# A change to a kernel

A Trainium2 kernel in raw Bass. Each change is traced through the code before it is run; then its result is given, and at the end why.

## The inputs

From the reference program:

~~~python
kernel_name = 'mk_adaln_ffn_d1_seqx_r2_54912a'
_drawn_inputs = setup_inputs
def setup_inputs(seed: int=0):
    np.random.seed(seed)
    _w = jnp.asarray
    def _rec_inputs():
        import jax
        import jax.numpy as jnp
        _rk = jax.random.key(seed)
        x = -7.109e-05 + 0.9999 * jax.random.normal(jax.random.fold_in(_rk, 1), (8, 512, 512), jnp.float32)
        _lenS = 512 - jax.random.randint(jax.random.fold_in(_rk, 7), (8,), 0, max(1, 512 // 4) + 1, jnp.int32)
        _lenS2 = 512 - jax.random.randint(jax.random.fold_in(_rk, 8), (8,), 0, max(1, 512 // 4) + 1, jnp.int32)
        cond_512 = 0.0061147 + 1.02565 * jax.random.normal(jax.random.fold_in(_rk, 11), (8, 256), jnp.float32)
        return (x, cond_512)
    x, cond_512 = _rec_inputs()
    def _L0_cond_setup():
        import jax, jax.numpy as jnp
        import numpy as np
        W_DIM = 256
        CLAMP = 256.0
        key = jax.random.key(seed)
        ks = jax.random.split(key, 6)
        B, L, C = (8, 4096, 512)
        return {'x': jax.random.normal(ks[0], (B, L, C), dtype=jnp.float32), 'w': jax.random.normal(ks[1], (B, W_DIM), dtype=jnp.float32), 'weight': jax.random.normal(ks[2], (C, C), dtype=jnp.float32), 'bias': jax.random.normal(ks[3], (C,), dtype=jnp.float32), 'affine_w': jax.random.normal(ks[4], (C, W_DIM), dtype=jnp.float32), 'affine_b': jnp.ones((C,), dtype=jnp.float32)}
    _L0_cond_all = _L0_cond_setup()
    _L0_cond_in = {k: v for k, v in _L0_cond_all.items() if k in ('weight', 'bias', 'affine_w', 'affine_b')}
    del _L0_cond_all
    def _L0_ffn_setup():
        import jax, jax.numpy as jnp
        import numpy as np
        from math import ceil
        CAPACITY_FACTOR = 2.0
        MIN_CAPACITY = 4
        key = jax.random.key(seed)
        ks = jax.random.split(key, 4)
        B, S, D, Di, E = (4, 1024, 512, 2048, 8)
        x = jax.random.normal(ks[0], (B, S, D), dtype=jnp.float32)
        Wr = jax.random.normal(ks[1], (D, E), dtype=jnp.float32) * D ** (-0.5)
        W1 = jax.random.normal(ks[2], (E, D, Di), dtype=jnp.float32) * D ** (-0.5)
        b1 = jnp.zeros((E, Di), dtype=jnp.float32)
        W2 = jax.random.normal(ks[3], (E, Di, D), dtype=jnp.float32) * Di ** (-0.5)
        b2 = jnp.zeros((E, D), dtype=jnp.float32)
        return {'x': x, 'Wr': Wr, 'W1': W1, 'b1': b1, 'W2': W2, 'b2': b2}
    _L0_ffn_all = _L0_ffn_setup()
    _L0_ffn_in = {k: v for k, v in _L0_ffn_all.items() if k in ('Wr', 'W1', 'b1', 'W2', 'b2')}
    del _L0_ffn_all
    return {'x': x, 'cond_512': cond_512, 'L0_cond_weight': _L0_cond_in['weight'], 'L0_cond_bias': _L0_cond_in['bias'], 'L0_cond_affine_w': _L0_cond_in['affine_w'], 'L0_cond_affine_b': _L0_cond_in['affine_b'], 'L0_ffn_Wr': _L0_ffn_in['Wr'], 'L0_ffn_W1': _L0_ffn_in['W1'], 'L0_ffn_b1': _L0_ffn_in['b1'], 'L0_ffn_W2': _L0_ffn_in['W2'], 'L0_ffn_b2': _L0_ffn_in['b2']}
def setup_inputs(seed=0):
    import zlib
    import numpy as np
    out = dict(_drawn_inputs(seed))
    spreads = {'L0_cond_affine_b': (1.0, 0.2), 'L0_ffn_b1': (0.0, 0.272), 'L0_ffn_b2': (0.0, 0.1)}
    factors = {}
    for name, (base, spread) in spreads.items():
        noise = np.random.default_rng([zlib.crc32(name.encode()), seed]).standard_normal(out[name].shape)
        drawn = base * np.exp(spread * noise) if base else spread * noise
        out[name] = jnp.asarray(drawn.astype(out[name].dtype))
    for name, factor in factors.items():
        out[name] = (out[name] * factor).astype(out[name].dtype)
    return out
~~~

## The kernel

This version passes the check below. Parts that the changes do not touch are left out, as marked.

~~~python
import concourse.bass as bass
from concourse import mybir
from contextlib import ExitStack
def adaln_moe_kernel(nc, xT, x, condT, WT, biasT, affWT, affbT, WrT, W1, b1T, W2, b2, out):
    f32 = mybir.dt.float32
    f32r = mybir.dt.float32r
    bf16 = mybir.dt.bfloat16
    i32 = mybir.dt.int32
    u32 = mybir.dt.uint32
    u16 = mybir.dt.uint16
    ALU = mybir.AluOpType
    ACT = mybir.ActivationFunctionType
    AX = mybir.AxisListType
    NB = 8
    NT = 32
    E = 8
    K = 1024
    NU = 2 * E
    NJ = 16
    NBLK = NU * NJ
    CLAMP = 256.0
    y_d = nc.dram_tensor("y_rows", (NT * 128, 1024), u16, kind="Internal").ap()
    ctx = ExitStack()
    with ctx:
        def sb(name, shape, dt):
            return ctx.enter_context(nc.sbuf_tensor(name, shape, dt))
        def sem(name):
            return ctx.enter_context(nc.semaphore(name))
        R = sb("Rraw", [128, NJ, 1024], f32)
        W1S = sb("W1S", [128, 3, 2, 512], f32r)
        W2S = sb("W2S", [128, 3, 2, 512], f32r)
        XT = sb("XT", [128, 2, 2, 4, 512], f32r)
        HS = sb("HS", [128, 3, 2, 512], f32r)
        HF = sb("HF", [128, 2, 512], f32)
        XR = sb("XR", [128, 4, 1024], u16)
        XU = sb("XU", [128, 4, 8, 128], u16)
        XF = sb("XF", [128, 2, 512], f32)
        YH = sb("YH", [128, 4, 512], f32r)
        YL = sb("YL", [128, 4, 512], f32r)
        OB = sb("OB", [128, 4, 512], f32)
        B2 = sb("B2", [128, 2, 512], f32)
        OH = sb("OH", [128, 2, 8, 128], bf16)
        RH = sb("RH", [128, 5, NT, 8], bf16)
        V = sb("V", [128, 5, NT, 8], bf16)
        HM = sb("HM", [128, NT, 8], bf16)
        S = sb("S", [128, NT, E], f32)
        S2 = sb("S2", [128, 256], f32)
        slo = sb("slo", [128, NT, E], i32)
        shi = sb("shi", [128, NT, E], i32)
        ident = sb("ident", [128, 128], f32)
        io128 = sb("io128", [128, 128], f32)
        BO = sb("BO", [128, 128], bf16)
        TRI = sb("TRI", [128, 128], bf16)
        b1 = sb("b1", [128, E * NJ], f32)
        idx = sb("idx", [128, E, 8], u32)
        G = sb("G", [128, E, 8], f32)
        cand = sb("cand", [128, 1], i32)
        clo = sb("clo", [128, 1], i32)
        chi = sb("chi", [128, 1], i32)
        cnt = sb("cnt", [128, 1], bf16)
        r1 = sb("r1", [128, 4], bf16)
        affb = sb("affb", [128, 4], f32)
        biasc = sb("biasc", [128, 4], f32)
        wr = sb("wr", [128, 4, E], f32)
        IR = sb("IR", [128, 128], f32r)
        RW = sb("RW", [128, 4, 2 * E], f32r)
        L1 = sb("L1", [2 * E, 512], f32)
        PS = sb("PS", [2 * E, E], f32)
        BOS = sb("BOS", [128, 128], bf16)
        KR = sb("KR", [1, 128], bf16)
        KC = sb("KC", [1, 2], bf16)
        cT = sb("cT", [128, 2, NB], f32)
# ... lines 73 to 80 left out
        def slot2(s):
            return R[:, s:s + 2, :].rearrange("p s n -> p (s n)").rearrange("p (c n) -> p c n", c=4)
        XB = [slot2(14), slot2(12)]
        YT = [slot2(10), slot2(8)]
        WTraw = slot2(6)
        WSQ = slot2(4)
        AWT = R[:, 2, :].rearrange("p (k n) -> p k n", k=2)
        SC = OB[:, :, :].rearrange("p c n -> p (c n)")
        sg, se, mg, me, junk = (SC[:, 256 * i:256 * i + 256] for i in range(5))
        S2h = SC[:, 1280:1408].bitcast(bf16)
        sa = YH[:, 0, 0:256]
        sbq = YH[:, 1, 0:256]
        sr = R[:, 5, 0:256]
        sr2 = R[:, 5, 256:512]
        XW = XF[:, :, :].rearrange("p a n -> p (a n)")
        taken = [0]
        def early(dims, dt):
            n = 1
            for d in dims:
                n *= d
            words = (n + 1) // 2 if dt == bf16 else n
            v = XW[:, taken[0]:taken[0] + words]
            taken[0] += words
            v = v if dt == f32 else v.bitcast(dt)
            v = v[:, 0:n]
            if len(dims) == 2:
                v = v.rearrange("p (a b) -> p a b", a=dims[0])
            return v
# ... lines 109 to 117 left out
        TT = early([11, 8], i32)
        C0 = early([8], i32)
        CN = early([8, 8], i32)
# ... lines 121 to 124 left out
        sw0 = early([2, NT], f32)
        sl0 = early([NT], i32)
        ON = early([128], bf16)
        OS = early([128], bf16)
        DT = early([128], bf16)
        ones = sb("ones", [1, 128], bf16)
        kmag = sb("kmag", [1, 2, 128], bf16)
        Jt = sb("Jt", [128, 128], i32)
        BBt = ctx.enter_context(nc.psum_tensor("BBt", [128, 4, 512], f32))
        Pt = ctx.enter_context(nc.psum_tensor("Pt", [128, 4, 512], f32))
        BB = [BBt[:, i, :] for i in range(4)]
        TB, IB = Pt[:, 0, :], Pt[:, 1, :]
        AB = [Pt[:, 2, :], Pt[:, 3, :]]
        YP = [R[:, 4:6, :].rearrange("p s n -> p (s n)").bitcast(u16).rearrange("p (t k n) -> p t k n", t=4, k=8),
              XU[:, :, :, :]]
        def planes(b, h, c):
            return YP[b % 2][:, :, 4 * h + c, :]
        def words(b, c):
            return YT[b % 2][:, c, :].bitcast(u16).rearrange("p (t n h) -> p t n h", t=4, h=2)
        def wt(hl, c):
            return W1S[:, c, hl, :] if c < 3 else W2S[:, 0, hl, :]
        def halves(n):
            return XF[:, n % 2, :].bitcast(u16).rearrange("p (n h) -> p n h", h=2)
        def onehot(e, q):
            if e == 0 and q >= 2:
                return HF[:, q - 2, :].bitcast(bf16).rearrange("p (k n) -> p k n", k=8)
            return OH[:, q % 2, :, :]
        def x_block(u, t):
            return 10 + t if u == 1 else 6 + 2 * t
        def asf(ap):
            return ap.bitcast(f32)
        s_c = {n: sem(f"s_c_{n}") for n in ("aff", "small", "bias", "b1")}
        s_wt = [sem(f"s_wt{c}") for c in range(4)]
        s_x0 = [sem(f"s_x0{c}") for c in range(4)]
        s_x = [sem(f"s_x{i}") for i in range(2)]
        s_id = sem("s_id")
        s_cst = sem("s_cst")
        s_sp = sem("s_sp")
        s_sty = sem("s_sty")
        s_wsq = sem("s_wsq")
        s_dp = sem("s_dp")
# ... lines 166 to 188 left out
        s_xt = [sem(f"s_xt{i}") for i in range(4)]
# ... lines 190 to 196 left out
        s_cnt = sem("s_cnt")
# ... lines 198 to 207 left out
        s_v = sem("s_v")
# ... lines 209 to 233 left out
        def _(eng):
# ... lines 235 to 244 left out
            def load_w(e, j):
                eng.dma_start(R[:, j, 0:512], W1[e, j]).then_inc(s_raw[j], 16)
                eng.dma_start(R[:, j, 512:1024], W2[e, j]).then_inc(s_raw[j], 16)
            def load_b2(e):
                eng.dma_start(B2[:, e % 2, :], b2[e:e + 1, :].broadcast_to([128, 512])).then_inc(s_b2[e % 2], 16)
            load_w(0, 0)
            load_w(0, 1)
            load_b2(0)
            load_b2(1)
            def y_rows(b):
                eng.wait_ge(s_pu, 4 * (b + 1))
                eng.wait_ge(s_pl, 4 * (b + 1))
                for t in range(4):
                    if b:
                        eng.wait_ge(s_yd[t], 16 * b)
                    eng.dma_start_transpose(XR[:, t, :].rearrange("p (k n) -> p k n", k=8),
                                            YP[b % 2][:, t, :, :].rearrange("p k n -> p (k n)")).then_inc(s_rt[t], 16)
            def y_store(b):
                for t in range(4):
                    n = 4 * b + t
                    eng.wait_ge(s_rt[t], 16 * (b + 1))
                    eng.dma_start(y_d[128 * n:128 * n + 128, :], XR[:, t, :]).then_inc(s_yd[t], 16)
# ... lines 267 to 283 left out
            def transposes(u):
                for t in range(4):
                    n = 4 * (u - 1) + t
                    eng.wait_ge(s_gat[t], 16 * (u + 1))
                    if u:
                        eng.wait_ge(s_it, n + 1)
                        eng.wait_ge(s_il, n + 1)
                    eng.dma_start_transpose(XU[:, t, :, :], XR[:, t, :]).then_inc(s_xt[t], 16)
            transposes(0)
            for j in range(3, 6):
# ... lines 294 to 310 left out
        def _(eng):
            eng.memset(ident[:, :], 0.0).then_inc(s_p, 1)
            eng.wait_ge(s_p, 1)
            eng.affine_select(out=ident[:, :], in_=ident[:, :], compare_op=ALU.not_equal, fill=1.0,
                              base=0, pattern=[[-1, 128]], channel_multiplier=1).then_inc(s_id, 1)
            eng.memset(gtab[:, :], 0.0).then_inc(s_cst, 1)
            eng.iota(io128[:, :], pattern=[[1, 128]], base=0, channel_multiplier=0,
                     allow_small_or_imprecise_dtypes=True).then_inc(s_cst, 1)
            eng.iota(Jt[:, :], pattern=[[1, 128]], base=128, channel_multiplier=-1).then_inc(s_cst, 1)
            eng.iota(V[:, 0, :, :], pattern=[[0, 256]], base=0, channel_multiplier=1,
                     allow_small_or_imprecise_dtypes=True).then_inc(s_cst, 1)
            eng.iota(V[:, 1, :, :], pattern=[[128, NT], [0, 8]], base=0, channel_multiplier=0,
                     allow_small_or_imprecise_dtypes=True).then_inc(s_cst, 1)
            eng.memset(PS[:, :], 0.0).then_inc(s_p, 1)
            eng.wait_ge(s_p, 2)
# ... lines 326 to 328 left out
            eng.affine_select(out=PS[:, :], in_=PS[:, :], compare_op=ALU.not_equal, fill=1.0,
                              base=-E, pattern=[[-1, E]], channel_multiplier=1).then_inc(s_cst, 1)
            eng.memset(KR[:, :], 2.0 ** 64).then_inc(s_cst, 1)
            eng.memset(KC[:, 0:1], -float(K)).then_inc(s_cst, 1)
            eng.memset(ones[:, :], 1.0).then_inc(s_cst, 1)
            eng.memset(ON[:, :], 1.0).then_inc(s_cst, 1)
# ... lines 335 to 337 left out
            eng.memset(kmag[:, 1, :], -1.0).then_inc(s_cst, 1)
            eng.memset(KC[:, 1:2], 0.5).then_inc(s_cst, 1)
            Sf = S[:, :, :].rearrange("p t e -> p (t e)")
            Vf = [V[:, i, :, :].rearrange("p t e -> p (t e)") for i in range(5)]
# ... lines 342 to 355 left out
            eng.tensor_tensor(RH[:, :, :, :], V[:, :, :, 0:1].broadcast_to([128, 5, NT, 8]),
                              HM[:, None, :, :].broadcast_to([128, 5, NT, 8]), ALU.mult).then_inc(s_R, 1)
            def gather(u):
                eng.wait_ge(s_idx, u // 2 + 1)
                for t in range(4):
                    c = 4 * (u % 2) + t
                    if u:
                        eng.wait_ge(s_xt[t], 16 * u)
                    eng.indirect_dma_start(
                        XR[:, t, :], None, y_d[:, :],
                        bass.IndirectOffsetOnAxis(idx[:, u // 2, c:c + 1], 0),
                        bounds_check=NT * 128 - 1, oob_is_err=True).then_inc(s_gat[t], 16)
            def scatter(u):
                if u == 0:
# ... lines 370 to 372 left out
                for t in range(4):
                    c = 4 * (u % 2) + t
                    eng.wait_ge(s_ob, 4 * u + t + 1)
                    eng.indirect_dma_start(
                        out[:, :], bass.IndirectOffsetOnAxis(idx[:, u // 2, c:c + 1], 0),
                        OB[:, t, :], None,
                        bounds_check=NT * 128 - 1, oob_is_err=True,
                        compute_op=ALU.add).then_inc(s_sc, 16)
            for i in range(4):
                eng.wait_ge(s_yd[i], 16 * 8)
# ... lines 383 to 391 left out
        def _(eng):
            def xm_hi(b, cs):
                eng.wait_ge(s_x[b % 2], 16 * ((b + 1) // 2))
                if b >= 2:
                    eng.wait_ge(s_cp, 4 * (b - 1))
                for c in cs:
                    eng.activation(XT[:, b % 2, 0, c, :], XB[b % 2][:, c, :], ACT.Copy,
                                   scale=sty[:, c, b:b + 1]).then_inc(s_xmh, 1)
            def evac(b, o):
                eng.wait_ge(s_cp, 4 * b + o + 1)
                if b >= 2:
                    eng.wait_ge(s_yl, 4 * (b - 1))
                eng.activation(YT[b % 2][:, o, :], BB[o][:, :], ACT.Identity,
                               scale=dco[:, o, b:b + 1], bias=biasc[:, o:o + 1]).then_inc(s_ce, 1)
            def y_hi(b, c):
                if b and c == 0:
                    eng.wait_ge(s_rp, b)
                eng.wait_ge(s_cl, 4 * b + c + 1)
                eng.activation(YH[:, c, :], YT[b % 2][:, c, :], ACT.Copy).then_inc(s_yh, 1)
            def upper(b, c):
                if b >= 2 and c == 0:
                    for t in range(4):
                        eng.wait_ge(s_rt[t], 16 * (b - 1))
                eng.wait_ge(s_cl, 4 * b + c + 1)
                eng.activation(planes(b, 0, c), words(b, c)[:, :, :, 1], ACT.Copy).then_inc(s_pu, 1)
            def l1(b):
                eng.wait_ge(s_rp, b + 1)
                if b:
                    eng.wait_ge(s_lt, b)
                eng.activation(L1[:, :], (TB, IB)[b % 2][0:2 * E, :], ACT.Copy).then_inc(s_l1, 1)
            def exps(b):
                eng.wait_ge(s_lg, b + 1)
                eng.activation(ex[:, :, :], lg[:, :, :], ACT.Exp).then_inc(s_ex, 1)
# ... lines 425 to 434 left out
            eng.activation(RW[:, :, 0:E], wr[:, :, :], ACT.Copy).then_inc(s_wr, 1)
            eng.wait_ge(s_id, 1)
            eng.activation(IR[:, :], ident[:, :], ACT.Copy).then_inc(s_idr, 1)
            eng.wait_ge(s_dvv, 1)
            eng.activation(dsq[:, :, :], dv[:, :, :], ACT.Sqrt).then_inc(s_dsq, 1)
# ... lines 440 to 468 left out
            def w1_hi(i):
                j = i % NJ
                eng.wait_ge(s_raw[j], 32 * (i // 32 + 1))
                if i >= 3:
                    eng.wait_ge(s_A, i - 2)
                elif i < 3:
                    eng.wait_ge(s_cp, 4 * NB)
                eng.activation(W1S[:, i % 3, 0, :], R[:, j, 0:512], ACT.Copy).then_inc(s_w1h, 1)
            def w2_hi(i):
                j = i % NJ
                eng.wait_ge(s_raw[j], 32 * (i // 32 + 1))
                if i >= 3:
                    eng.wait_ge(s_B, i - 2)
                eng.activation(W2S[:, i % 3, 0, :], R[:, j, 512:1024], ACT.Copy).then_inc(s_w2h, 1)
            def x_upper(u, t):
                n = 4 * u + t
                eng.wait_ge(s_xt[t], 16 * (u + 1))
                if n >= 2:
                    eng.wait_ge(s_xl, n - 1)
                eng.activation(halves(n)[:, :, 1], XU[:, t, 0:4, :].rearrange("p c n -> p (c n)"),
                               ACT.Copy).then_inc(s_it, 1)
            def x_hi(u, t):
                n = 4 * u + t
                eng.wait_ge(s_it, n + 1)
                eng.wait_ge(s_il, n + 1)
                if u >= 2:
                    eng.wait_ge(s_A, NJ * (u - 1))
                eng.activation(XT[:, u % 2, 0, :, 128 * t:128 * t + 128],
                               XF[:, n % 2, :].rearrange("p (c n) -> p c n", c=4), ACT.Copy).then_inc(s_xh, 1)
# ... lines 498 to 504 left out
            for i in range(NBLK):
# ... lines 506 to 514 left out
                eng.activation(HF[:, i % 2, :], AB[i % 2][:, :], ACT.Gelu, bias=bias)
                eng.activation(HS[:, i % 3, 0, :], AB[i % 2][:, :], ACT.Gelu, bias=bias).then_inc(s_g, 1)
                u, j = i // NJ, i % NJ
                for t in range(4):
# ... lines 519 to 524 left out
        def _(eng):
            chain = [0]
            def link(ins):
                chain[0] += 1
                ins.then_inc(s_v, 1)
                eng.wait_ge(s_v, chain[0])
            eng.wait_ge(s_c["aff"], 48)
            def style(c):
                eng.wait_ge(s_sp, c + 1)
                eng.scalar_tensor_tensor(sty[:, c, :], (TB, IB, *AB)[c][:, 0:8], 1.0 / 16.0,
                                         affb[:, c:c + 1].broadcast_to([128, NB]), ALU.mult, ALU.add).then_inc(s_sty, 1)
            def xm_lo_chunk(b, c):
                eng.wait_ge(s_xmh, 4 * b + c + 1)
                eng.scalar_tensor_tensor(XT[:, b % 2, 1, c, :], XB[b % 2][:, c, :], sty[:, c, b:b + 1],
                                         asf(XT[:, b % 2, 0, c, :]), ALU.mult, ALU.subtract).then_inc(s_xml, 1)
# ... lines 540 to 553 left out
            def xm_lo(b, cs):
                eng.wait_ge(s_x[b % 2], 16 * ((b + 1) // 2))
                for c in cs:
                    xm_lo_chunk(b, c)
# ... lines 558 to 573 left out
            eng.tensor_scalar(dv[:, :, :], TB[:, 0:32].rearrange("p (c b) -> p c b", c=4), 1e-8, None,
                              ALU.add).then_inc(s_dvv, 1)
            eng.wait_ge(s_dsq, 1)
            link(eng.reciprocal(dr[:, :, :], dsq[:, :, :]))
# ... lines 578 to 581 left out
            def clip(b, o):
                eng.wait_ge(s_ce, 4 * b + o + 1)
                yv = YT[b % 2][:, o, :]
                eng.tensor_scalar(yv, yv, -CLAMP, CLAMP, ALU.max, ALU.min).then_inc(s_cl, 1)
            def y_lo(b, c):
                eng.wait_ge(s_yh, 4 * b + c + 1)
                eng.tensor_tensor(YL[:, c, :], YT[b % 2][:, c, :], asf(YH[:, c, :]),
                                  ALU.subtract).then_inc(s_yl, 1)
            def lower(b, c):
                if b >= 2 and c == 0:
                    for t in range(4):
                        eng.wait_ge(s_rt[t], 16 * (b - 1))
                eng.wait_ge(s_cl, 4 * b + c + 1)
                eng.tensor_copy(planes(b, 1, c), words(b, c)[:, :, :, 0]).then_inc(s_pl, 1)
            def softmax(q):
# ... lines 597 to 606 left out
                eng.tensor_tensor(S[:, 4 * q:4 * q + 4, :], ex[:, :, :],
                                  rs[:, :, None].broadcast_to([128, 4, E]), ALU.mult).then_inc(s_S, 1)
            for b in range(NB):
                clip(b, 0)
# ... lines 611 to 634 left out
            C0f, CNf = C0[:, :].bitcast(f32), CN[:, :, :].bitcast(f32)
            link(eng.tensor_copy(C0[:, :], TT[:, 0, :]))
            for m in range(10):
                link(eng.tensor_tensor(ge0[:, :, :], S0[:, None, :].broadcast_to([128, 7, NT]),
                                       C0f[:, 1:8, None].broadcast_to([128, 7, NT]), ALU.is_ge))
                with nc.allow_low_precision(reason="counts up to 32 are exact"):
                    eng.tensor_reduce(cnt0[:, :], ge0[:, :, :], AX.X, ALU.add).then_inc(s_cnt0, 1)
                eng.tensor_tensor(CN[:, :, :], C0[:, :, None].broadcast_to([128, 8, 8]),
                                  TT[:, m + 1:m + 2, :].broadcast_to([128, 8, 8]), ALU.bitwise_or).then_inc(s_v, 1)
                chain[0] += 1
                eng.wait_ge(s_pc0, m + 1)
                eng.wait_ge(s_v, chain[0])
                link(eng.tensor_tensor(CNf[:, 1:8, :], (IB, AB[0])[m % 2][:, 0:7, None].broadcast_to([128, 7, 8]),
                                       CNf[:, 1:8, :], ALU.min))
                link(eng.tensor_reduce(C0f, CNf.rearrange("p i j -> p j i"), AX.X, ALU.max))
            eng.tensor_scalar(mge[:, 0, :], S0, C0f[:, 0:1], None, ALU.is_gt)
            eng.tensor_scalar(mge[:, 1, :], S0, C0f[:, 0:1], None, ALU.is_equal).then_inc(s_m0, 1)
            eng.wait_ge(s_rk0, 1)
            tot, rk = AB[1][:, 0:2 * NT], AB[1][:, 2 * NT:4 * NT]
            link(eng.tensor_tensor_scan(sc0[:, :], tot, sw0.rearrange("p k t -> p (k t)"), 0.0, ALU.add, ALU.add))
            link(eng.tensor_tensor(sw0[:, :, :].rearrange("p k t -> p (k t)"), sc0[:, :], rk, ALU.add))
            link(eng.tensor_tensor(sw0[:, :, :], sw0[:, :, :], mge[:, :, :], ALU.mult))
            link(eng.scalar_tensor_tensor(sl0[:, :], sw0[:, 0, :], -1.0, sw0[:, 1, :], ALU.add, ALU.add))
            eng.tensor_scalar(slo0[:, :], sl0[:, :], 127, None, ALU.bitwise_and)
            link(eng.tensor_scalar(shi0[:, :], sl0[:, :], 7, None, ALU.arith_shift_right))
            def prepare():
                eng.memset(cand[:, :], 1 << 29)
                eng.wait_ge(s_s2t, 1)
                link(eng.tensor_copy(S2[:, :], TB[:, 0:256]))
                link(eng.tensor_copy(S2h.bitcast(u16), S2[:, :].bitcast(u16)[:, 1::2]))
            def count(n):
                bit = 29 - n
                src, dst = (S2h, junk[:, 0:128].bitcast(bf16)) if bit >= 16 else (S2[:, :], junk)
                eng.tensor_scalar(dst, src, cand[:, :].bitcast(f32), None, ALU.is_ge, ALU.add,
                                  accum_out=cnt[:, :]).then_inc(s_cnt, 1)
                half = (1 << (bit - 1)) if bit else 0
                eng.tensor_scalar(clo[:, :], cand[:, :], 1 << bit, half, ALU.bitwise_xor, ALU.bitwise_or)
                eng.tensor_scalar(chi[:, :], cand[:, :], half, None, ALU.bitwise_or).then_inc(s_v, 1)
                chain[0] += 1
            def select(n):
                eng.wait_ge(s_pc, n + 1)
                eng.wait_ge(s_v, chain[0])
                link(eng.tensor_scalar(cand[:, :].bitcast(f32), (IB, TB)[n % 2][:, 0:1], clo[:, :].bitcast(f32),
                                       chi[:, :].bitcast(f32), ALU.max, ALU.min))
            thr = cand[:, :].bitcast(f32)
            def ranks():
                for h in range(2):
                    q = slice(128 * h, 128 * h + 128)
                    eng.tensor_scalar(mg[:, q], S2[:, q], thr, None, ALU.is_gt, ALU.add, accum_out=r1[:, h:h + 1])
                    last = eng.tensor_scalar(me[:, q], S2[:, q], thr, None, ALU.is_equal, ALU.add,
                                             accum_out=r1[:, 2 + h:3 + h])
                last.then_inc(s_rr, 1)
                eng.wait_ge(s_rr, 1)
                for h in range(2):
                    q = slice(128 * h, 128 * h + 128)
                    eng.tensor_tensor_scan(sg[:, q], mg[:, q], mg[:, q], 0.0, ALU.add, ALU.max)
                    last = eng.tensor_tensor_scan(se[:, q], me[:, q], me[:, q], 0.0, ALU.add, ALU.max)
                link(last)
            def offsets():
                eng.wait_ge(s_off, 1)
                for h in range(2):
                    q = slice(128 * h, 128 * h + 128)
                    eng.scalar_tensor_tensor(sa[:, q], sg[:, q], IB[:, h:h + 1], mg[:, q], ALU.add, ALU.mult)
                    eng.scalar_tensor_tensor(sbq[:, q], se[:, q], IB[:, 2 + h:3 + h], me[:, q],
                                             ALU.add, ALU.mult).then_inc(s_slot, 1)
            def slots():
                eng.wait_ge(s_slt, 1)
                bits = TB[:, 0:256].bitcast(i32)
                eng.tensor_scalar(slo[:, :, :].rearrange("p t e -> p (t e)"), bits, 127, None, ALU.bitwise_and)
                link(eng.tensor_scalar(shi[:, :, :].rearrange("p t e -> p (t e)"), bits, 0x7FFFFF, 7,
                                       ALU.bitwise_and, ALU.arith_shift_right))
            def search_1(i):
                if 2 <= i <= 14:
                    select(2 * i - 1)
                    count(2 * i)
                if i == 15:
                    select(29)
                    ranks()
                if i == 16:
                    slots()
            def search_2(i):
                if 2 <= i <= 14:
                    select(2 * i)
                    count(2 * i + 1)
                if i == 15:
                    offsets()
            def build_rhs(e):
                if e:
                    eng.wait_ge(s_im, 4 * e)
                hi = shi[:, :, e:e + 1] if e else shi0[:, :, None]
                eng.tensor_tensor(HM[:, :, :], hi.broadcast_to([128, NT, 8]),
                                  io128[:, None, 0:8].broadcast_to([128, NT, 8]), ALU.is_equal).then_inc(s_hm, 1)
                if e == 0:
                    return
                eng.wait_ge(s_hm, e + 1)
                eng.tensor_tensor(RH[:, :, :, :], V[:, :, :, e:e + 1].broadcast_to([128, 5, NT, 8]),
                                  HM[:, None, :, :].broadcast_to([128, 5, NT, 8]), ALU.mult).then_inc(s_R, 1)
            def build_oh(e, q):
                n = 4 * e + q
                if n >= 4:
                    eng.wait_ge(s_im, n - 1)
                eng.tensor_tensor(onehot(e, q),
                                  (slo[:, 8 * q:8 * q + 8, e:e + 1] if e else
                                   slo0[:, 8 * q:8 * q + 8, None]).broadcast_to([128, 8, 128]),
                                  io128[:, None, :].broadcast_to([128, 8, 128]), ALU.is_equal).then_inc(s_oh, 1)
            def finish_idx(e):
                eng.wait_ge(s_im, 4 * e + 4)
                v = IB[:, 0:40].rearrange("p (v h) -> p h v", v=5)
                with nc.allow_low_precision(reason="token numbers below 4096 are exact"):
                    eng.tensor_reduce(idx[:, e, :], v[:, :, 0:2], AX.X, ALU.add).then_inc(s_idx, 1)
                eng.tensor_reduce(G[:, e, :], v[:, :, 2:5], AX.X, ALU.add).then_inc(s_imc, 1)
            build_rhs(0)
            for q in range(4):
                build_oh(0, q)
            finish_idx(0)
            def w1_lo(i):
                eng.wait_ge(s_w1h, i + 1)
                eng.tensor_tensor(W1S[:, i % 3, 1, :], R[:, i % NJ, 0:512], asf(W1S[:, i % 3, 0, :]),
                                  ALU.subtract).then_inc(s_w1l, 1)
            def w2_lo(i):
                eng.wait_ge(s_w2h, i + 1)
                eng.tensor_tensor(W2S[:, i % 3, 1, :], R[:, i % NJ, 512:1024], asf(W2S[:, i % 3, 0, :]),
                                  ALU.subtract).then_inc(s_w2l, 1)
            def x_lower(u, t):
                n = 4 * u + t
                eng.wait_ge(s_xt[t], 16 * (u + 1))
                if n >= 2:
                    eng.wait_ge(s_xh, n - 1)
                    eng.wait_ge(s_xl, n - 1)
                eng.tensor_copy(halves(n)[:, :, 0], XU[:, t, 4:8, :].rearrange("p c n -> p (c n)")).then_inc(s_il, 1)
            def x_lo(u, t):
                n = 4 * u + t
                eng.wait_ge(s_xh, n + 1)
                q = slice(128 * t, 128 * t + 128)
                eng.tensor_tensor(XT[:, u % 2, 1, :, q], XF[:, n % 2, :].rearrange("p (c n) -> p c n", c=4),
                                  asf(XT[:, u % 2, 0, :, q]), ALU.subtract).then_inc(s_xl, 1)
            def evac_add(u):
                e = u // 2
                eng.wait_ge(s_b2[e % 2], 16 * (e // 2 + 1))
                if u:
                    eng.wait_ge(s_sc, 64 * u)
                for t in range(4):
                    if t < 3:
                        eng.wait_ge(s_Bt, 3 * u + t + 1)
                    else:
                        eng.wait_ge(s_B, NJ * (u + 1))
                    eng.tensor_tensor(OB[:, t, :], BB[t][:, :], B2[:, e % 2, :], ALU.add).then_inc(s_ev, 1)
                    if u == NU - 1:
                        evac_mul(u, t)
            def evac_mul(u, t):
                e = u // 2
                eng.wait_ge(s_imc, e + 1)
                c = 4 * (u % 2) + t
                eng.wait_ge(s_ev, 4 * u + t + 1)
                eng.tensor_scalar(OB[:, t, :], OB[:, t, :], G[:, e, c:c + 1], None, ALU.mult).then_inc(s_ob, 1)
            w1_lo(0)
            w1_lo(1)
            prepare()
            count(0)
            for n in range(1, 4):
                select(n - 1)
                count(n)
            for t in range(4):
                x_lower(0, t)
                x_lo(0, t)
            for i in range(NBLK + 2):
                if i + 2 < NBLK:
                    w1_lo(i + 2)
                search_1(i)
                if i < NBLK:
                    w2_lo(i)
                    eng.wait_ge(s_g, i + 1)
                    eng.tensor_tensor(HS[:, i % 3, 1, :], HF[:, i % 2, :], asf(HS[:, i % 3, 0, :]),
                                      ALU.subtract).then_inc(s_hl, 1)
                search_2(i)
                u, j = i // NJ, i % NJ
                if u >= 1 and j == 1:
                    evac_add(u - 1)
                if u >= 1 and j == 2 and i < NBLK:
                    for t in range(4):
                        evac_mul(u - 1, t)
                for t in range(4):
                    if u + 1 < NU and j == x_block(u, t) + 1:
                        x_lo(u + 1, t)
                for t in range(4):
                    if u + 1 < NU and j == x_block(u, t):
                        x_lower(u + 1, t)
                if u == 1:
                    if j == 0:
                        build_rhs(1)
                    if 3 <= j <= 6:
                        build_oh(1, j - 3)
                    if j == 8:
                        finish_idx(1)
                if u % 2 == 0 and 0 < u < NU - 2:
                    e = u // 2 + 1
                    if j == 3:
                        build_rhs(e)
                    if j in (3, 5, 7, 9):
                        build_oh(e, (j - 3) // 2)
                    if j == 13:
                        finish_idx(e)
        @block.tensor
        def _(eng):
            mm = nc.tensor.matmul
            eng.wait_ge(s_c["aff"], 48)
            for c in range(4):
                for k in range(2):
                    last = mm((TB, IB, *AB)[c][:, 0:8], AWT[:, k, 128 * c:128 * c + 128], cT[:, k, :],
                              start=(k == 0), stop=(k == 1))
                last.then_inc(s_sp, 1)
            def demod(n):
                o, c = n // 4, n % 4
                if n == 0:
                    eng.wait_ge(s_wsq, 1)
                    eng.wait_ge(s_sty, 5)
                mm(TB[:, 8 * o:8 * o + 8], WSQ[:, c, 128 * o:128 * o + 128], sty2[:, c, :],
                   start=(c == 0), stop=(c == 3)).then_inc(s_dp, 1)
            def cond(b, o, cs):
                if b and cs[0] == 0:
                    eng.wait_ge(s_ce, 4 * (b - 1) + o + 1)
                for c in cs:
                    if o == 0:
                        eng.wait_ge(s_xmh, 4 * b + c + 1)
                        eng.wait_ge(s_xml, 4 * b + c + 1)
                    for n, (a, d) in enumerate(((0, 0), (0, 1), (1, 0))):
                        last = mm(BB[o][:, :], wt(a, c)[:, 128 * o:128 * o + 128], XT[:, b % 2, d, c, :],
                                  start=(c == 0 and n == 0), stop=(c == 3 and n == 2))
                if cs[-1] == 3:
                    last.then_inc(s_cp, 1)
# ... lines 865 to 891 left out
            def router_t(b):
                if b == 0:
                    eng.wait_ge(s_cst, 15)
                if b >= 2:
                    eng.wait_ge(s_lg, b - 1)
                eng.wait_ge(s_l1, b + 1)
                for t in range(4):
                    last = mm(AB[b % 2][:, E * t:E * t + E], L1[:, 128 * t:128 * t + 128], PS[:, :],
                              start=True, stop=True)
                last.then_inc(s_lt, 1)
            cond0()
# ... lines 903 to 911 left out
            for m in range(10):
                pc = (IB, AB[0])[m % 2][:, 0:7]
                for i in range(2):
                    mm(pc, KR[:, :], KC[:, i:i + 1].broadcast_to([1, 7]), start=(i == 0), stop=False)
                eng.wait_ge(s_cnt0, m + 1)
                mm(pc, OS[:, :], cnt0[:, :], start=False, stop=True).then_inc(s_pc0, 1)
            eng.wait_ge(s_m0, 1)
            mk = mge[:, :, :].rearrange("p k t -> p (k t)")
            mm(AB[1][:, 0:2 * NT], ON[:, :], mk, start=True, stop=True)
            mm(AB[1][:, 2 * NT:4 * NT], DT[:, :], mk, start=True, stop=True).then_inc(s_rk0, 1)
            def to_rows():
                for h in range(2):
                    last = nc.tensor.transpose(TB[:, 128 * h:128 * h + 128],
                                               S[:, 16 * h:16 * h + 16, :].rearrange("p t e -> p (t e)"),
                                               ident[:, :])
                last.then_inc(s_s2t, 1)
            def count(n):
                if n == 0:
                    eng.wait_ge(s_imc, 1)
                pc = (IB, TB)[n % 2][:, 0:1]
                for i in range(2):
                    mm(pc, KR[:, :], KC[:, i:i + 1], start=(i == 0), stop=False)
                eng.wait_ge(s_cnt, n + 1)
                mm(pc, BOS[:, :], cnt[:, :], start=False, stop=True).then_inc(s_pc, 1)
            def offsets():
                eng.wait_ge(s_rr, 1)
                mm(IB[:, 0:4], TRI[:, :], r1[:, 0:4], start=True, stop=False)
                mm(IB[:, 1:4:2], BO[:, :], r1[:, 0:4:2], start=False, stop=False)
                mm(IB[:, 2:4], BO[:, :], r1[:, 0:1].broadcast_to([128, 2]), start=False, stop=False)
                mm(IB[:, 2:4], BO[:, :], r1[:, 1:2].broadcast_to([128, 2]), start=False, stop=True).then_inc(s_off, 1)
            def slots():
                for h in range(2):
                    for n in range(2):
                        mm(TB[:, 128 * h:128 * h + 128], ones[:, :], kmag[:, n, :], start=(n == 0), stop=False)
                    eng.wait_ge(s_slot, h + 1)
                    for n, v in enumerate((sa, sbq)):
                        last = mm(TB[:, 128 * h:128 * h + 128], v[:, 128 * h:128 * h + 128], IR[:, :],
                                  start=False, stop=(n == 1))
                last.then_inc(s_slt, 1)
            def search_1(i):
                if 2 <= i <= 14:
                    count(2 * i)
                if i == 15:
                    offsets()
            def search_2(i):
                if 2 <= i <= 14:
                    count(2 * i + 1)
                if i == 15:
                    slots()
            def lists(e, q):
                if q == 0:
                    eng.wait_ge(s_R, e + 1)
                    if e:
                        eng.wait_ge(s_imc, e)
                eng.wait_ge(s_oh, 4 * e + q + 1)
                for k in range(8):
                    t = 8 * q + k
                    last = mm(IB[:, 0:40].rearrange("p (v h) -> p v h", v=5), onehot(e, q)[:, k, :],
                              RH[:, :, t, :], start=(t == 0), stop=(t == NT - 1))
                last.then_inc(s_im, 1)
            def A(i):
                u = i // NJ
                if i % NJ == 0:
                    eng.wait_ge(s_xh, 4 * u + 4)
                    eng.wait_ge(s_xl, 4 * u + 4)
                if i >= 2:
                    eng.wait_ge(s_g, i - 1)
                eng.wait_ge(s_w1h, i + 1)
                eng.wait_ge(s_w1l, i + 1)
                for c in range(4):
                    for n, (a, d) in enumerate(((0, 0), (0, 1), (1, 0))):
                        last = mm(AB[i % 2][:, :], W1S[:, i % 3, a, 128 * c:128 * c + 128], XT[:, u % 2, d, c, :],
                                  start=(c == 0 and n == 0), stop=(c == 3 and n == 2))
                last.then_inc(s_A, 1)
            def A_pair(i, t):
                eng.wait_ge(s_xh, t + 2)
                eng.wait_ge(s_w1h, i + 1)
                eng.wait_ge(s_w1l, i + 1)
                q = slice(128 * t, 128 * t + 256)
                order = [(c, a, 0) for c in range(4) for a in range(2)] + [(c, 0, 1) for c in range(4)]
                for n, (c, a, d) in enumerate(order):
                    if n == 8:
                        eng.wait_ge(s_xl, t + 2)
                    last = mm(AB[i][:, q], W1S[:, i, a, 128 * c:128 * c + 128], XT[:, 0, d, c, q],
                              start=(n == 0), stop=(n == 11))
                if t == 2:
                    last.then_inc(s_A, 1)
            def B_last():
                for i in (NBLK - 2, NBLK - 1):
                    eng.wait_ge(s_w2h, i + 1)
                    eng.wait_ge(s_w2l, i + 1)
                    eng.wait_ge(s_g, i + 1)
                    eng.wait_ge(s_hl, i + 1)
                for t in range(4):
                    for i in (NBLK - 2, NBLK - 1):
                        for n, (a, d) in enumerate(((0, 0), (0, 1), (1, 0))):
                            last = mm(BB[t][:, :], HS[:, i % 3, a, 128 * t:128 * t + 128], W2S[:, i % 3, d, :],
                                      start=False, stop=(i == NBLK - 1 and n == 2))
                    if t < 3:
                        last.then_inc(s_Bt, 1)
                last.then_inc(s_B, 2)
            def B(i):
                u, j = i // NJ, i % NJ
                eng.wait_ge(s_w2h, i + 1)
                eng.wait_ge(s_w2l, i + 1)
                eng.wait_ge(s_g, i + 1)
                eng.wait_ge(s_hl, i + 1)
                for t in range(4):
                    if j == 0 and u:
                        eng.wait_ge(s_ev, 4 * (u - 1) + t + 1)
                    for n, (a, d) in enumerate(((0, 0), (0, 1), (1, 0))):
                        last = mm(BB[t][:, :], HS[:, i % 3, a, 128 * t:128 * t + 128], W2S[:, i % 3, d, :],
                                  start=(j == 0 and n == 0), stop=(j == NJ - 1 and n == 2))
                    if j == NJ - 1 and t < 3:
                        last.then_inc(s_Bt, 1)
                last.then_inc(s_B, 1)
            for q in range(4):
                lists(0, q)
            to_rows()
            for n in range(4):
                count(n)
            for t in (0, 2):
                A_pair(0, t)
                A_pair(1, t)
            for i in range(2, NBLK + 1):
                if i < NBLK:
                    A(i)
                search_1(i)
                u, j = i // NJ, i % NJ
                if u % 2 == 0 and 0 < u < NU - 2 and j in (5, 7, 9, 11):
                    lists(u // 2 + 1, (j - 5) // 2)
                if u == 1 and 4 <= j <= 7:
                    lists(1, j - 4)
                if i == NBLK:
                    B_last()
                else:
                    B(i - 2)
                search_2(i)
_OUT = (8, 512, 512)
def kernel(x, cond_512, L0_cond_weight, L0_cond_bias, L0_cond_affine_w, L0_cond_affine_b, L0_ffn_Wr,
           L0_ffn_W1, L0_ffn_b1, L0_ffn_W2, L0_ffn_b2):
    import numpy as np
    import concourse.bacc as bacc
    from concourse import mybir
    from concourse.bass_utils import run_bass_kernel_spmd
    def chunks(a, n):
        a = np.asarray(a)
        return np.ascontiguousarray(a.reshape(n, 128, -1).transpose(1, 0, 2))
    x = np.asarray(x)
    arrays = {
        "xT": np.ascontiguousarray(x.reshape(8, 512, 4, 128).transpose(0, 3, 2, 1)),
        "x": np.ascontiguousarray(x.reshape(4096, 512)),
        "condT": chunks(np.asarray(cond_512).T, 2),
        "WT": chunks(np.asarray(L0_cond_weight).T, 4),
        "biasT": np.ascontiguousarray(np.asarray(L0_cond_bias).reshape(4, 128).T),
        "affWT": chunks(np.asarray(L0_cond_affine_w).T, 2),
        "affbT": np.ascontiguousarray(np.asarray(L0_cond_affine_b).reshape(4, 128).T),
        "WrT": chunks(L0_ffn_Wr, 4),
        "W1": np.ascontiguousarray(
            np.asarray(L0_ffn_W1).reshape(8, 4, 128, 16, 128).transpose(0, 3, 2, 1, 4)).reshape(8, 16, 128, 512),
        "b1T": np.ascontiguousarray(np.asarray(L0_ffn_b1).reshape(8, 16, 128).transpose(2, 0, 1)).reshape(128, 128),
        "W2": np.ascontiguousarray(np.asarray(L0_ffn_W2).reshape(8, 16, 128, 512)),
        "b2": np.ascontiguousarray(np.asarray(L0_ffn_b2)),
    }
    nc = bacc.Bacc("TRN2", target_bir_lowering=False, num_devices=1)
    f32 = mybir.dt.float32
    args = {n: nc.dram_tensor(f"in_{n}", a.shape, f32, kind="ExternalInput").ap() for n, a in arrays.items()}
    out = nc.dram_tensor("out_0", (4096, 512), f32, kind="ExternalOutput").ap()
    adaln_moe_kernel(nc, out=out, **args)
    r = run_bass_kernel_spmd(nc, [{f"in_{n}": a for n, a in arrays.items()}], core_ids=[0])
    return r.results[0]["out_0"].reshape(_OUT)
~~~

## The check

Each version is built for the chip and then run in the instruction-level simulator with its race detector on. The run must end, and the outputs must be finite and agree with the reference within bounds. A version can fail by a data race, a semaphore race, a deadlock, NaN or inf, wrong values, a read of memory that it has not written, or a refusal by the build. The simulator fills memory that was never written with NaN and refuses most reads of bytes that still belong to an earlier tile.

## Change 1, to the kernel above

~~~diff
--- before.py
+++ after.py
@@ -54,10 +54,9 @@
         b1 = sb("b1", [128, E * NJ], f32)
         idx = sb("idx", [128, E, 8], u32)
         G = sb("G", [128, E, 8], f32)
-        cand = sb("cand", [128, 1], i32)
-        clo = sb("clo", [128, 1], i32)
-        chi = sb("chi", [128, 1], i32)
-        cnt = sb("cnt", [128, 1], bf16)
+        cand = sb("cand", [128, 4], i32)
+        cnext = sb("cnext", [128, 4, 4], i32)
+        cnt = sb("cnt", [128, 3], bf16)
         r1 = sb("r1", [128, 4], bf16)
         affb = sb("affb", [128, 4], f32)
         biasc = sb("biasc", [128, 4], f32)
@@ -150,7 +149,7 @@
                 return HF[:, q - 2, :].bitcast(bf16).rearrange("p (k n) -> p k n", k=8)
             return OH[:, q % 2, :, :]
         def x_block(u, t):
-            return 10 + t if u == 1 else 6 + 2 * t
+            return (11, 12, 12, 13)[t] if u == 1 else 6 + 2 * t
         def asf(ap):
             return ap.bitcast(f32)
         s_c = {n: sem(f"s_c_{n}") for n in ("aff", "small", "bias", "b1")}
@@ -657,26 +656,31 @@
             link(eng.scalar_tensor_tensor(sl0[:, :], sw0[:, 0, :], -1.0, sw0[:, 1, :], ALU.add, ALU.add))
             eng.tensor_scalar(slo0[:, :], sl0[:, :], 127, None, ALU.bitwise_and)
             link(eng.tensor_scalar(shi0[:, :], sl0[:, :], 7, None, ALU.arith_shift_right))
+            candf, cnextf = cand[:, :].bitcast(f32), cnext[:, :, :].bitcast(f32)
             def prepare():
-                eng.memset(cand[:, :], 1 << 29)
+                for k in range(4):
+                    eng.memset(cand[:, k:k + 1], k << 28)
                 eng.wait_ge(s_s2t, 1)
                 link(eng.tensor_copy(S2[:, :], TB[:, 0:256]))
                 link(eng.tensor_copy(S2h.bitcast(u16), S2[:, :].bitcast(u16)[:, 1::2]))
             def count(n):
-                bit = 29 - n
-                src, dst = (S2h, junk[:, 0:128].bitcast(bf16)) if bit >= 16 else (S2[:, :], junk)
-                eng.tensor_scalar(dst, src, cand[:, :].bitcast(f32), None, ALU.is_ge, ALU.add,
-                                  accum_out=cnt[:, :]).then_inc(s_cnt, 1)
-                half = (1 << (bit - 1)) if bit else 0
-                eng.tensor_scalar(clo[:, :], cand[:, :], 1 << bit, half, ALU.bitwise_xor, ALU.bitwise_or)
-                eng.tensor_scalar(chi[:, :], cand[:, :], half, None, ALU.bitwise_or).then_inc(s_v, 1)
+                step = 1 << (28 - 2 * n)
+                src, dst = (S2h, junk[:, 0:128].bitcast(bf16)) if step >= 1 << 16 else (S2[:, :], junk)
+                for k in range(1, 4):
+                    last = eng.tensor_scalar(dst, src, candf[:, k:k + 1], None, ALU.is_ge, ALU.add,
+                                             accum_out=cnt[:, k - 1:k])
+                last.then_inc(s_cnt, 1)
+                for k in range(4):
+                    last = eng.tensor_scalar(cnext[:, :, k], cand[:, :], k * (step >> 2), None, ALU.bitwise_or)
+                last.then_inc(s_v, 1)
                 chain[0] += 1
             def select(n):
                 eng.wait_ge(s_pc, n + 1)
                 eng.wait_ge(s_v, chain[0])
-                link(eng.tensor_scalar(cand[:, :].bitcast(f32), (IB, TB)[n % 2][:, 0:1], clo[:, :].bitcast(f32),
-                                       chi[:, :].bitcast(f32), ALU.max, ALU.min))
-            thr = cand[:, :].bitcast(f32)
+                link(eng.tensor_tensor(cnextf[:, 1:4, :], (IB, TB)[n % 2][:, 0:3, None].broadcast_to([128, 3, 4]),
+                                       cnextf[:, 1:4, :], ALU.min))
+                link(eng.tensor_reduce(candf, cnextf.rearrange("p i j -> p j i"), AX.X, ALU.max))
+            thr = candf[:, 0:1]
             def ranks():
                 for h in range(2):
                     q = slice(128 * h, 128 * h + 128)
@@ -703,21 +707,17 @@
                 eng.tensor_scalar(slo[:, :, :].rearrange("p t e -> p (t e)"), bits, 127, None, ALU.bitwise_and)
                 link(eng.tensor_scalar(shi[:, :, :].rearrange("p t e -> p (t e)"), bits, 0x7FFFFF, 7,
                                        ALU.bitwise_and, ALU.arith_shift_right))
-            def search_1(i):
+            def search(i):
                 if 2 <= i <= 14:
-                    select(2 * i - 1)
-                    count(2 * i)
+                    select(i - 1)
+                    count(i)
                 if i == 15:
-                    select(29)
+                    select(14)
                     ranks()
                 if i == 16:
+                    offsets()
+                if i == 17:
                     slots()
-            def search_2(i):
-                if 2 <= i <= 14:
-                    select(2 * i)
-                    count(2 * i + 1)
-                if i == 15:
-                    offsets()
             def build_rhs(e):
                 if e:
                     eng.wait_ge(s_im, 4 * e)
@@ -791,22 +791,20 @@
             w1_lo(1)
             prepare()
             count(0)
-            for n in range(1, 4):
-                select(n - 1)
-                count(n)
+            select(0)
+            count(1)
             for t in range(4):
                 x_lower(0, t)
                 x_lo(0, t)
             for i in range(NBLK + 2):
                 if i + 2 < NBLK:
                     w1_lo(i + 2)
-                search_1(i)
                 if i < NBLK:
                     w2_lo(i)
                     eng.wait_ge(s_g, i + 1)
                     eng.tensor_tensor(HS[:, i % 3, 1, :], HF[:, i % 2, :], asf(HS[:, i % 3, 0, :]),
                                       ALU.subtract).then_inc(s_hl, 1)
-                search_2(i)
+                search(i)
                 u, j = i // NJ, i % NJ
                 if u >= 1 and j == 1:
                     evac_add(u - 1)
@@ -820,11 +818,11 @@
                     if u + 1 < NU and j == x_block(u, t):
                         x_lower(u + 1, t)
                 if u == 1:
-                    if j == 0:
+                    if j == 3:
                         build_rhs(1)
-                    if 3 <= j <= 6:
-                        build_oh(1, j - 3)
-                    if j == 8:
+                    if 4 <= j <= 7:
+                        build_oh(1, j - 4)
+                    if j == 9:
                         finish_idx(1)
                 if u % 2 == 0 and 0 < u < NU - 2:
                     e = u // 2 + 1
@@ -837,6 +835,9 @@
         @block.tensor
         def _(eng):
             mm = nc.tensor.matmul
+            eng.wait_ge(s_id, 1)
+            for n in range(7):
+                mm(BB[0][:, 0:128], ident[:, :], ident[:, :], start=True, stop=True)
             eng.wait_ge(s_c["aff"], 48)
             for c in range(4):
                 for k in range(2):
@@ -928,9 +929,9 @@
             def count(n):
                 if n == 0:
                     eng.wait_ge(s_imc, 1)
-                pc = (IB, TB)[n % 2][:, 0:1]
+                pc = (IB, TB)[n % 2][:, 0:3]
                 for i in range(2):
-                    mm(pc, KR[:, :], KC[:, i:i + 1], start=(i == 0), stop=False)
+                    mm(pc, KR[:, :], KC[:, i:i + 1].broadcast_to([1, 3]), start=(i == 0), stop=False)
                 eng.wait_ge(s_cnt, n + 1)
                 mm(pc, BOS[:, :], cnt[:, :], start=False, stop=True).then_inc(s_pc, 1)
             def offsets():
@@ -948,15 +949,12 @@
                         last = mm(TB[:, 128 * h:128 * h + 128], v[:, 128 * h:128 * h + 128], IR[:, :],
                                   start=False, stop=(n == 1))
                 last.then_inc(s_slt, 1)
-            def search_1(i):
-                if 2 <= i <= 14:
-                    count(2 * i)
-                if i == 15:
+            def search(i):
+                if 3 <= i <= 15:
+                    count(i - 1)
+                if i == 16:
                     offsets()
-            def search_2(i):
-                if 2 <= i <= 14:
-                    count(2 * i + 1)
-                if i == 15:
+                if i == 17:
                     slots()
             def lists(e, q):
                 if q == 0:
@@ -1028,25 +1026,27 @@
             for q in range(4):
                 lists(0, q)
             to_rows()
-            for n in range(4):
+            for n in range(2):
                 count(n)
+            eng.wait_ge(s_xt[0], 16)
+            for n in range(8):
+                mm(AB[0][:, :], IR[:, :], YH[:, n % 4, :], start=True, stop=True)
             for t in (0, 2):
                 A_pair(0, t)
                 A_pair(1, t)
             for i in range(2, NBLK + 1):
                 if i < NBLK:
                     A(i)
-                search_1(i)
+                search(i)
                 u, j = i // NJ, i % NJ
                 if u % 2 == 0 and 0 < u < NU - 2 and j in (5, 7, 9, 11):
                     lists(u // 2 + 1, (j - 5) // 2)
-                if u == 1 and 4 <= j <= 7:
-                    lists(1, j - 4)
+                if u == 1 and 5 <= j <= 8:
+                    lists(1, j - 5)
                 if i == NBLK:
                     B_last()
                 else:
                     B(i - 2)
-                search_2(i)
 _OUT = (8, 512, 512)
 def kernel(x, cond_512, L0_cond_weight, L0_cond_bias, L0_cond_affine_w, L0_cond_affine_b, L0_ffn_Wr,
            L0_ffn_W1, L0_ffn_b1, L0_ffn_W2, L0_ffn_b2):
~~~

### Trace

1. The hunks, in order.
- H1: `cand` [128,4], `cnext` [128,4,4] and `cnt` [128,3] replace `cand`, `clo`, `chi`, `cnt`.
- H2: `x_block(1,t)` becomes 11, 12, 12, 13; XU, XF, `s_xt`, `s_it`, `s_il`, `s_xh`, `s_xl`.
- H3: VectorE `prepare`, `count`, `select`: radix-4 search, 15 rounds; `junk`, `cnt`, IB/TB[:,0:3], `s_cnt`, `s_pc`, `s_v`.
- H4: VectorE `search`: `ranks` at i=15, `offsets` 16, `slots` 17.
- H5: prologue `count(0)`, `select(0)`, `count(1)`; `search(i)` after the HS step.
- H6: `build_rhs(1)` at j=3, `build_oh(1,·)` j=4..7, `finish_idx(1)` j=9.
- H7: seven matmuls of `ident` into BB[0][:,0:128].
- H8: TensorE `count` writes three columns.
- H9: TensorE `search`: `count(i-1)` at i=3..15, `offsets` 16, `slots` 17.
- H10: eight matmuls IR×YH into AB[0]; `lists(1,·)` at j=5..8.

2. Search arithmetic. n=0: step 2^28, candidates 0..3 × 2^28, sub-step 2^26. n=6: step 2^16, bf16 source, low 16 bits of the candidates zero. n=7: step 2^14, fp32 source. n=14: step 1, `step >> 2` = 0, so `cnext[:, i, k]` = `cand[:, i]`. The PSUM value is a large multiple of (count − 1024 + 0.5), with KR = 2^64; the scale of BOS is set in lines left out. `min` keeps row i where the count suffices and makes it negative otherwise. Row 0 is untouched, so `max` over i picks the largest passing row. Bits 29..0 are all decided and column 0 holds the threshold. All patterns stay below 2^30, so none is NaN.

3. Operands. `3 << 28` = 805306368 fits i32; the largest immediate, 3·2^26, likewise. `select` has one PSUM input, fp32 views on both sides. The matmul into `pc` has `cnt` [128,3] as moving operand and `KC` broadcast to [1,3]. H10 uses IR and YH, both f32r, N=512, one bank. All legal.

4. First reads. `cand` is set by four memsets on disjoint columns, followed by two `link` calls before `count(0)`. `cnext` is written whole in `count` (four disjoint columns k), and `select` waits `s_v >= chain[0]`. `cand` is rewritten by the linked reduce only after that same wait. YH is written whole by `y_hi` c=0..3; H10 waits `s_xt[0] >= 16`, behind gather and `s_yd`. IR carries `s_idr`, on which TensorE does not wait; the `s_ce` waits in `cond` are on later ScalarE instructions.

5. The three counts inside `count(n)`. For k=1, 2, 3 the instruction is `eng.tensor_scalar(dst, src, candf[:, k:k + 1], ..., accum_out=cnt[:, k - 1:k])`. `dst` is the same for all three: `junk[:, 0:128]` as bf16 for n ≤ 6, `junk` whole for n ≥ 7, that is OB bytes 4096..4607 or 4096..5119 of each partition. Only the third has `then_inc(s_cnt, 1)`, and no wait stands between them. Does anything order write k=1 before write k=2? In the old code one write of `junk` occurred per round, and the next came after `select`, which waits `s_v` (incremented by a later VectorE instruction) and then links. In the printed old VectorE code, unlinked neighbours write disjoint bytes: `mge[:,0]`/`mge[:,1]`, halves q of `mg`/`me`/`sg`/`se`, `slo`/`shi`, `clo`/`chi`. The Trainium skill, "VectorE: DVE Perf Modes", states that the drain after an op is a start-to-start gap and not a visibility fence, and that an instruction which is not held starts before earlier ones finish. Here all operands start in quadrant 0, so k=2 is not held. On write-after-write in particular that page measures nothing; it gives no order to rely on. One nearby pattern exists on TensorE (repeated matmuls into one bank), where PSUM writes land in issue order per the Trainium skill, "PSUM — Partial Sum Buffer"; that is stated for TensorE only. Finding: three VectorE writes to the same SBUF bytes with no semaphore between them, first at `count(0)`. The contents of `junk` are never read, so values do not suffer; the accesses remain unordered.

6. Handshake counts. VectorE: count 0, 1, then i=2..14 give `s_cnt` = 15. TensorE: count 0, 1, then count(2) at i=3 to count(14) at i=15, `s_pc` = 15. VectorE i=2: `select(1)` needs `s_pc >= 2`, met in the TensorE prologue. TensorE i=3: `count(2)` needs `s_cnt >= 3`, from VectorE i=2, which needs `s_g >= 3`, hence A(2), already issued. VectorE i=14: `select(13)` needs TensorE i=14. i=15: `select(14)` needs `s_pc >= 15` from TensorE i=15, which needs only VectorE i=14. No cycle.

7. PSUM banks in the search. TensorE `count(n)` writes its seed matmuls before waiting `s_cnt`. That bank was last read by `select(n-2)`; `count(n-1)` on TensorE waited `s_cnt >= n`, given after `select(n-2)` linked. `count(1)` writes TB after `s_cnt >= 1`, which follows the linked copy in `prepare`. `offsets` writes IB after `s_rr`, which follows `select(14)`. `slots` writes TB, last read by `select(13)`, before `s_rr`. `lists(1,0)` writes IB at i=21 after `s_R >= 2`, from VectorE i=19, past `offsets` at i=16. These close.

8. OB aliasing. `sg`, `se`, `mg`, `me` live in OB. `offsets` reads them at i=16; `evac_add(0)` writes OB at i=17, after `slots()` in the same trip, which waits `s_slt` (behind `s_slot >= 2`) and links. That wait closes it.

9. Expert 1 lists and gather. `build_oh(1,q)` at i=20..23 waits `s_im >= 3+q`: q=2 needs 5, from `lists(1,0)` at TensorE i=21; q=3 needs 6, from i=22. `lists(1,3)` at i=24 needs `s_oh >= 8` from VectorE i=23. `finish_idx(1)` at i=25 needs `s_im >= 8`, met at i=24. `x_lower(2,0)` at i=27 needs `s_xt[0] >= 48`, behind `gather(2)` and `s_idx >= 2`, given at i=25. The interleaving of gather and scatter on GpSimd and the SP loop are left out.

10. XF with j = 11, 12, 12, 13. n=8..11. j=11: `x_lower(2,0)`. j=12: `x_lo(2,0)` gives `s_xl` = 9, then `x_lower(2,1)` needs 8 and `x_lower(2,2)` needs 9 with `s_xh >= 9`. j=13: `x_lo(2,1)`, `x_lo(2,2)` give 11, `x_lower(2,3)` needs 10. j=14: `x_lo(2,3)`. `x_upper(2,2)` needs `s_xl >= 9`, given after `x_hi(2,0)`. The ScalarE placement is left out; the printed waits are consistent.

11. H7 and H10. H7 waits `s_id`, and BB[0] has no printed earlier user. H10 writes AB[0], last read in the `m` loop, ahead of `s_imc >= 1`, which `count(0)` waits. Its YH reads precede A(0), and VectorE writes `sa`/`sbq` only after `s_off`. `A_pair` restarts the bank with `start=True`.

12. Weighing. The arithmetic, counts and banks hold, and no printed wait forms a cycle. The one open item is step 5: the k=2 write of `junk` in `count(0)` follows the k=1 write with nothing between, on every schedule. The forecast is a data race there; the version passes only if same-engine write-after-write is taken as ordered.

Verdict before the run: it fails with a data race (chance of passing: 42 in 100).

### Result

The version failed with a data race.

~~~text
RaceCondition: Single-core race (core 0)
WRITE(OB) without proper synchronization with prior op WRITE(OB) which is DVE instruction #276, but this WRITE is only synchronized with DVE instructions through #275.
Prior Instruction I-5516 : DVE TensorScalarPtr wait:S[s_v]>=81 out=[dt.bfloat16@OB_set+2048:[[4096, 128], [1, 256]], dt.bfloat16@cnt_set:[[3, 128], [1, 1]]] in=[dt.bfloat16@OB_set+2560:[[4096, 128], [1, 256]], dt.float32@cand_set+1:[[4, 128], [1, 1]]] op0=AluOpType.is_ge reverse0=False op1=AluOpType.add reverse1=False apply_transpose=False is_tensor_scalar_addr=False is_scalar_tensor_tensor=False is_tensor_tensor_scan=False negate_second_output=False 
Current Instruction I-5517 : DVE TensorScalarPtr out=[dt.bfloat16@OB_set+2048:[[4096, 128], [1, 256]], dt.bfloat16@cnt_set+1:[[3, 128], [1, 1]]] in=[dt.bfloat16@OB_set+2560:[[4096, 128], [1, 256]], dt.float32@cand_set+2:[[4, 128], [1, 1]]] op0=AluOpType.is_ge reverse0=False op1=AluOpType.add reverse1=False apply_transpose=False is_tensor_scalar_addr=False is_scalar_tensor_tensor=False is_tensor_tensor_scan=False negate_second_output=False 
~~~

## Why change 1 failed

Another version passed the same check. Against the failing version:

~~~diff
--- before.py
+++ after.py
@@ -665,9 +665,10 @@
                 link(eng.tensor_copy(S2h.bitcast(u16), S2[:, :].bitcast(u16)[:, 1::2]))
             def count(n):
                 step = 1 << (28 - 2 * n)
-                src, dst = (S2h, junk[:, 0:128].bitcast(bf16)) if step >= 1 << 16 else (S2[:, :], junk)
+                fine = step < 1 << 16
                 for k in range(1, 4):
-                    last = eng.tensor_scalar(dst, src, candf[:, k:k + 1], None, ALU.is_ge, ALU.add,
+                    dst = (junk, sg, se)[k - 1]
+                    last = eng.tensor_scalar(dst if fine else dst[:, 0:128].bitcast(bf16), S2[:, :] if fine else S2h, candf[:, k:k + 1], None, ALU.is_ge, ALU.add,
                                              accum_out=cnt[:, k - 1:k])
                 last.then_inc(s_cnt, 1)
                 for k in range(4):
~~~

In VectorE `count(n)`, `dst` is chosen once, and the loop `for k in range(1, 4)` issues three `eng.tensor_scalar(dst, src, candf[:, k:k + 1], ...)` with no wait between them. Only the third has `then_inc(s_cnt, 1)`. I-5516 (k=1, `cand_set+1`) and I-5517 (k=2, `cand_set+2`) both write 256 bf16 at `OB_set+2048`, which is `junk[:, 0:128]`, bytes 4096..4607. I-5516 carries `wait:S[s_v]>=81`; I-5517 carries none, so it is synchronized only through #275, not #276.

The rule comes from the message: two VectorE writes to the same bytes need proper synchronization between them, such as a wait or an explicit drain. It is not shown for every engine, since the seven unsynchronized TensorE matmuls into `BB[0][:, 0:128]` stand in the passing version too. The Trainium skill, "VectorE: DVE Perf Modes", measures stale read-after-write only, and says an unheld instruction starts early.

The original kernel wrote `junk` once per round, and `select` waited `s_v >= chain[0]` and linked before the next write.

The repair, `dst = (junk, sg, se)[k - 1]`, gives each k its own 256-word range of `SC`, which removes the overlap itself. `sg` and `se` are rewritten in `ranks` only after `select(14)`.

No printed line reads `junk`, and the three `accum_out` columns of `cnt` are disjoint, so the order of these writes changes no result; by the code only the checker objects (chip not run).

The trace in hindsight. The forecast was right. Step 5 decided it: one `dst` for k=1, 2, 3, no wait between, bytes 4096..4607, which matches `OB_set+2048` with 256 bf16. The result settles the doubt left in step 12: the checker does not take a write-after-write on VectorE as ordered. The passing version differs in effect only in `dst` (`fine` picks the same source as before), so the closures of steps 2 and 6 to 11 held in the simulator, and no second fault was named. Steps 2, 9 and 10 rested partly on left-out lines (the scale of BOS, the gather and scatter order, the ScalarE placement); step 11's remark on BB[0] covered printed lines only.

To carry over. When a change turns one `accum_out` instruction into a loop of several on VectorE in raw Bass, check the discarded main output too: each trip needs its own bytes, or a wait or an explicit drain before the next write.
